# A change to a kernel

A Trainium2 kernel in raw Bass. Each change is traced through the code before it is run; then its result is given, and at the end why.

## The inputs

From the reference program:

~~~python
kernel_name = 'mk_early_fusion_embed_d1_tok_img1024_r4_794f15'
~~~

The reference program's inputs, by name, type and shape:

~~~text
x: float32 [16, 3, 96, 96]
x_txt: int32 [16, 32]
L0_tok_W: float32 [256, 768]
L0_tok_b: float32 [256]
L0_txt_weight_l: float32 [32000, 128]
L0_txt_weight_r: float32 [128, 256]
L0_attn_W_q: float32 [256, 1024]
L0_attn_W_k: float32 [256, 1024]
L0_attn_W_v: float32 [256, 1024]
L0_attn_W_gate: float32 [256, 1024]
L0_attn_b_gate: float32 [1024]
L0_attn_W_o: float32 [1024, 256]
L0_ffn_Wg: float32 [256, 8]
L0_ffn_W1: float32 [8, 256, 512]
L0_ffn_b1: float32 [8, 512]
L0_ffn_W2: float32 [8, 512, 256]
L0_ffn_b2: float32 [8, 256]
~~~

## The kernel

This version passes the check below. Parts that the changes do not touch are left out, as marked.

~~~python
from contextlib import ExitStack
import numpy as np
import concourse.bass as bass
from concourse import mybir
F32 = mybir.dt.float32
F32R = mybir.dt.float32r
I32 = mybir.dt.int32
U32 = mybir.dt.uint32
ALU = mybir.AluOpType
ACT = mybir.ActivationFunctionType
AX_X = mybir.AxisListType.X
P = 128
B, NP, NT = 16, 36, 32
T = NP + NT
TOK = B * T
# ... lines 16 to 20 left out
E, FH = 8, 512
DC, PC, FC = D // P, PD // P, FH // P
HALF = TOK // 2
# ... lines 24 to 35 left out
VT = -(-TOK // P)
VC = -(-VT // 2)
VTAIL = TOK - (VT - 1) * P
IT = HP // 2
def score_parts(g):
    end, at, parts = GT * (g + 1), 0, []
# ... lines 42 to 53 left out
RT = -(-TOK // P)
DUP = RT * P - TOK
PICKS = 2
A = PICKS * RT
NB = (PICKS * TOK - E) // P + E
BN = -(-TOK // P)
OPB = (0, 1, 2, 3, 5, 4)
OW = D + E
LG = slice(P, P + E)
# ... lines 63 to 68 left out
def build(nc, x_idx, patches, w_tok, b_tok, w_l, w_r, w_attn, w_v, w_o, w_ot, w_gate, w_1, w_2, b_1, b_2, out, xrows, yrows):
    with ExitStack() as ctx:
        def sem(name):
            return ctx.enter_context(nc.semaphore(name))
# ... lines 73 to 79 left out
        hT = sb("hT", [P, DC, TOK])
        at_xn = cursor[0]
        xnhi = sb("xnhi", [P, DC, TOK], F32R)
        xnlo = sb("xnlo", [P, DC, TOK], F32R)
        start_o = cursor[0]
        oT = sb("oT", [P, HP, TOK])
# ... lines 86 to 113 left out
        row_no = sb("row_no", [P, RT, PICKS])
# ... lines 115 to 117 left out
        topi = sb("topi", [P, RT, E], U32)
        swap = sb("swap", [P, RT, PICKS + 1])
# ... lines 120 to 125 left out
        before = sb("before", [P, E])
# ... lines 127 to 138 left out
        u_g = sb("u_g", [P, TOK])
        U = sb("U", [P, TOK])
        invU = sb("invU", [P, TOK])
        qraw = sb("qraw", [P, TOK])
        kU = [sb(f"kU{i}", [P, VT * P]) for i in range(2)]
        ln_end = cursor[0]
        qA = [sb(f"qA{i}", [P, TOK]) for i in range(2)]
# ... lines 146 to 182 left out
        rank_e = sb("rank_e", [P, 2 * PICKS, E], at=over)
        rank_f = sb("rank_f", [P, A], at=over)
        place_of = sb("place_of", [P, A], at=over)
        high = sb("high", [P, A], at=over)
        assert over[0] <= start_o
        over = [start_o]
        more = sb("more", [P, E, BN], at=over)
        base_e = sb("base_e", [P, A, E], at=over)
        base = sb("base", [P, A], at=over)
        border = sb("border", [P, A], at=over)
        in_block = sb("in_block", [P, A, NB], F32R, at=over)
        table = sb("table", [P, NB], at=over)
        token = sb("token", [P, NB], at=over)
        spare = sb("spare", [P, NB], at=over)
        gather_u = sb("gather_u", [P, NB], U32, at=over)
        scatter_u = sb("scatter_u", [P, NB], U32, at=over)
        passed = sb("passed", [P, NB, E], at=over)
        owner = sb("owner", [P, NB], at=over)
        owner_i = sb("owner_i", [P, NB], I32, at=over)
        xg = [sb(f"xg{i}", [P, D], at=over) for i in range(XG)]
        xthi = [sb(f"xthi{i}", [P, D], F32R, at=over) for i in range(2)]
        xtlo = [sb(f"xtlo{i}", [P, D], F32R, at=over) for i in range(2)]
        hb = [sb(f"hb{i}", [P, FH], at=over) for i in range(2)]
        hr = [sb(f"hr{i}", [P, FH], at=over) for i in range(2)]
        yb = [sb(f"yb{i}", [P, D], at=over) for i in range(NY)]
        assert over[0] <= end_o, (over[0], end_o)
        over = [start]
        gx = sb("gx", [P, DC, TOK], at=over)
        gq, ga, gsum, gprod = (sb(n, [P, TOK], at=over) for n in ("gq", "ga", "gsum", "gprod"))
        gk = [sb(f"gk{i}", [P, TOK], at=over) for i in range(2)]
        gv = [sb(f"gv{i}", [P, TOK], at=over) for i in range(2)]
        head_sum = sb("head_sum", [P, P], at=over)
        gw = sb("gw", [P, WG], at=over)
        gneg = sb("gneg", [P, 1], at=over)
        assert over[0] <= pb_end
        assert cursor[0] <= nc.sbuf_usable_end, cursor[0]
        ps = ctx.enter_context(nc.psum_tensor("ps", [P, 8, 512], F32))
        def slot(k, n=GT):
            return ps[:, 2 * k:2 * k + 2, 0:n]
        def half(t, c, lead=()):
            return t[(slice(None),) + lead + (slice(c * HALF, (c + 1) * HALF),)].rearrange(
                "p (j n) -> p j n", j=2)
        def banks(t):
            return t.rearrange("p (j n) -> p j n", j=2)
        wot = oT[:, 0:DC, 0:HP * P]
        def stream_tile(i):
            return oT[:, DC + i, 0:D]
        def tile_bank(r):
            return (0, 1, 2, 3, 5, 6, 7, 4, 5)[r]
        def tile_tokens(r):
            return P if r < VT - 1 else VTAIL
        def turned(r):
            return ps[:, tile_bank(r), D:2 * D].rearrange("p (m t) -> p m t", t=P)[:, :, 0:tile_tokens(r)]
        def tile_of(t, r):
            return t[:, :, r * P:r * P + tile_tokens(r)]
        def summed(r):
            return ps[:, OPB[r % len(OPB)], 0:2 * (P + E)].rearrange("p (c n) -> p c n", n=P + E)[:, :, 0:P]
        def gated(r):
            return ps[:, OPB[r % len(OPB)], LG]
        def sum_bank(r):
            return {1: 0, 3: 1, 5: 2, 7: 7}[r]
        def token0(r):
            return min(r * P, TOK - P)
        def last_group(r):
            return (token0(r) + P - 1) // GT
        s_idx_in, s_idx, s_gath = sem("s_idx_in"), sem("s_idx"), sem("s_gath")
        s_emb_in = [[sem(f"s_emb_in{c}{i}") for i in range(len(p))] for c, p in enumerate((PIECES, LATER))]
        s_wr, s_btok, s_wo, s_wg = sem("s_wr"), sem("s_btok"), sem("s_wo"), sem("s_wg")
        s_const = sem("s_const")
        s_gt_mm, s_gt = sem("s_gt_mm"), sem("s_gt")
        s_patch_mm, s_text_mm, s_emb, s_txt = sem("s_patch_mm"), sem("s_text_mm"), sem("s_emb"), sem("s_txt")
        s_hturn, s_mom1, s_std, s_shift1, s_xn, s_xturn = (
            sem(n) for n in ("s_hturn", "s_mom1", "s_std", "s_shift1", "s_xn", "s_xturn"))
        s_xnhi, s_xnlo, s_whi0 = sem("s_xnhi"), sem("s_xnlo"), sem("s_whi0")
        s_wload = [sem("s_wload0"), sem("s_wload1")]
        s_whi, s_wlo = sem("s_whi"), sem("s_wlo")
        s_proj, s_exp, s_u, s_scan, s_ku = sem("s_proj"), sem("s_exp"), sem("s_u"), sem("s_scan"), sem("s_ku")
        s_uok, s_qraw, s_a, s_qa = sem("s_uok"), sem("s_qraw"), sem("s_a"), sem("s_qa")
        s_vmm, s_vev, s_pmm, s_p, s_omm, s_o = (sem(n) for n in ("s_vmm", "s_vev", "s_pmm", "s_p", "s_omm", "s_o"))
        s_wv, s_wvhi, s_wvlo = sem("s_wv"), sem("s_wvhi"), sem("s_wvlo")
# ... lines 263 to 268 stand in the diff
        s_yin = [[sem(f"s_yin{i}{n}") for n in range(len(COMB))] for i in range(PICKS)]
        s_comb = sem("s_comb")
        s_weight, s_sum, s_summed = sem("s_weight"), sem("s_sum"), sem("s_summed")
        s_part = sem("s_part")
        s_scat = [sem(f"s_scat{i}") for i in range(NY)]
        s_prob, s_exps, s_share, s_place, s_entry, s_tabmm, s_owner, s_tab = (
            sem(n) for n in ("s_prob", "s_exps", "s_share", "s_place", "s_entry", "s_tabmm", "s_owner", "s_tab"))
        s_w1, s_w2, s_bias, s_w1hi, s_w1lo, s_xthi = (
            sem(n) for n in ("s_w1", "s_w2", "s_bias", "s_w1hi", "s_w1lo", "s_xthi"))
        s_gx = [sem(f"s_gx{i}") for i in range(XG)]
        s_tx, s_xt, s_up, s_hb, s_th, s_hr, s_dn, s_yb = (
            sem(n) for n in ("s_tx", "s_xt", "s_up", "s_hb", "s_th", "s_hr", "s_dn", "s_yb"))
        s_gw, s_gset, s_gproj, s_gread, s_gterm, s_gbc, s_gdone = (
            sem(n) for n in ("s_gw", "s_gset", "s_gproj", "s_gread", "s_gterm", "s_gbc", "s_gdone"))
        s_link, s_link2, s_first, s_causal = sem("s_link"), sem("s_link2"), sem("s_first"), sem("s_causal")
        block = ctx.enter_context(nc.Block())
        def early(n, count):
            return isinstance(n, int) and n < count
        def proj_done(hp, mat, c):
            return MATS * c + mat + 1 if early(hp, 1) else 2 * MATS * hp + 2 * mat + c + 1
        def proj_slot(hp, mat, c):
            return {GATE: 0, KEY: 1, QUERY: 3}[mat] if early(hp, 1) else c
        EVEN, ODD = {3: 0, 4: 1, 5: 2}, {3: 3, 5: 4}
        FIRST = {1: 0, 2: 1, 3: 2, 4: 3, 5: 4}
        def value_chunks(hp):
            if hp == 1:
                return FIRST
            return {} if hp // 2 + 1 >= IT else ODD if hp % 2 else EVEN
        @block.sync
        def _(sp):
            sp.dma_start(idx_i[:], x_idx).then_inc(s_idx_in, 16)
            for i, (k0, k1) in enumerate(PIECES):
                k = slice(k0, k1)
                sp.dma_start(wtok[:, k], w_tok[:, k]).then_inc(s_emb_in[0][i], 16)
                sp.dma_start(pt[:, 0, k], patches[0, :, k]).then_inc(s_emb_in[0][i], 16)
                if i == 1:
                    sp.dma_start(wg[:], w_gate).then_inc(s_wg, 16)
                if i == 2:
                    sp.dma_start(btok[:], b_tok).then_inc(s_btok, 16)
            for i, (k0, k1) in enumerate(LATER):
                sp.dma_start(pt[:, 1, k0:k1], patches[1, :, k0:k1]).then_inc(s_emb_in[1][i], 16)
                if i == 0:
                    sp.dma_start(wr[:], w_r).then_inc(s_wr, 16)
            sp.dma_start(wraw[0][:], w_attn[0, :, 0:WA + 1]).then_inc(s_wload[0], 16)
            sp.dma_start(wv[:], w_v[0]).then_inc(s_wv, 16)
            sp.dma_start(wraw[1][:], w_attn[1, :, 0:WA + 1]).then_inc(s_wload[1], 16)
            sp.dma_start(wot, w_ot).then_inc(s_wot, 16)
            for m in range(DC):
                o = m * (P + E)
                sp.dma_start(wo[:, :, o:o + P], w_o[:, :, m * P:(m + 1) * P]).then_inc(s_wo, 16)
            sp.dma_start(b1[:], b_1).then_inc(s_bias, 16)
            def load_value_weights(k):
                sp.wait_ge(s_wvlo, k)
                sp.dma_start(wv[:], w_v[k]).then_inc(s_wv, 16)
            load_value_weights(1)
            for hp in range(1, HP):
                if hp + 1 < HP:
                    sp.wait_ge(s_wlo, hp)
                    sp.wait_ge(s_whi, hp)
                    sp.dma_start(wraw[(hp + 1) % 2][:], w_attn[hp + 1, :, 0:WA + 1]).then_inc(s_wload[(hp + 1) % 2], 16)
                k = hp // 2 + 1
                if hp % 2 and k + 1 < IT:
                    load_value_weights(k + 1)
                for e in (hp - 1,) if hp < HP - 1 else (hp - 1, hp):
                    sp.dma_start(w1[:, e], w_1[:, e]).then_inc(s_w1, 16)
            sp.wait_ge(s_ok, 1)
            in_range = sp.value_load(ok_sum[0:1, 0:1], min_val=0, max_val=P)
            with sp.If(in_range < P):
                with sp.Fori(0, HP) as hp:
                    sp.wait_ge(s_gdone, hp + 1)
                    sp.dma_start(gw[:], w_attn[bass.ds(hp, 1)].rearrange("o p n -> (o p) n")
                                 ).then_inc(s_gw, 16)
            sp.wait_ge(s_way, 1)
            sp.wait_ge(s_o, 4 * HP)
            sp.dma_start(w2[:], w_2).then_inc(s_w2, 16)
            sp.dma_start(b2[:], b_2.to_broadcast([P, E * D])).then_inc(s_bias, 16)
            for r in range(RT):
                sp.wait_ge(s_norm, r + 1)
                p0 = DUP if r == RT - 1 else 0
                for i in range(PICKS):
                    at = i * TOK + token0(r)
                    sp.dma_start(xrows[at + p0:at + P], xrow[p0:P, r]).then_inc(s_xrows, 16)
            sp.wait_ge(s_xrows, 16 * PICKS * RT)
            for i in range(PICKS):
                for k in range(NY):
                    sp.wait_ge(s_scat[k], 16 * len(range(k, NB - 1 + i, NY)))
                for n, (r0, r1) in enumerate(COMB):
                    at = i * TOK + min(r0 * P, TOK - P)
# ... lines 357 to 359 left out
            for n, (r0, r1) in enumerate(COMB):
# ... lines 361 to 366 left out
                else:
                    sp.dma_start(out[r0 * P:TOK], yin[DUP:P, 1, r0]).then_inc(s_out, 16)
# ... lines 369 to 377 left out
        def _(pe):
# ... lines 379 to 491 left out
            def value_tiles(j, bank):
                for q in range(2 if j < VC - 1 else 1):
                    r = 2 * j + q
                    w = P if r < VT - 1 else VTAIL
                    tok = slice(r * P, r * P + w)
# ... lines 497 to 506 left out
            def pair_scores(a, par, g, bank=4):
# ... lines 508 to 511 left out
                for r, t0, t1, at in PARTS[g]:
                    for h in range(2):
                        k = slice(DK * h, DK * (h + 1))
# ... lines 515 to 517 left out
            def mix(a, par, g, bank=7):
# ... lines 519 to 525 left out
                for r, t0, t1, at in PARTS[g]:
                    for lo, hi in ((t0, min(new, t1)), (max(new, t0), t1)):
                        for h in range(2 if lo < hi else 0):
                            last = pe.matmul(ps[DK * h:DK * (h + 1), bank, lo - GT * g:hi - GT * g],
                                             vt[(a // 2) % 2][:, r, par * P + DK * h:par * P + DK * (h + 1)],
                                             pb[g % 2][:, h, at + lo - t0:at + hi - t0],
# ... lines 532 to 592 left out
            def out_part(r, a0, a1):
                tok, bank = slice(token0(r), token0(r) + P), OPB[r % len(OPB)]
# ... lines 595 to 642 left out
            with pe.If(in_range < P):
                for r in range(4):
                    tok = slice(token0(r), token0(r) + P)
# ... lines 646 to 650 left out
            def count(r):
# ... lines 652 to 656 left out
                lo = PICKS * r * E
                def add(matrix, moved, c0, c1, start, stop=False):
                    return pe.matmul(ps[:, 7, lo + c0 * E:lo + c1 * E], matrix[:], moved, start=start, stop=stop)
                def all_of(q, i, c0, c1, start=False, stop=False):
                    return add(ones_m, pick[:, q, i:i + 1].to_broadcast([P, c1 - c0, E]), c0, c1, start, stop)
                n = PICKS if r < RT - 1 else PICKS + 1
                if r > 0:
                    add(ones_m, prev[:, r:r + 1].to_broadcast([P, n, E]), 0, n, True)
                add(tri, pick[:, r], 0, PICKS, r == 0)
# ... lines 666 to 704 left out
            def up(b, par):
# ... lines 706 to 709 left out
                for m in range(DC):
                    hi, lo = (t[:, bass.ds(e, 1), m * FH:(m + 1) * FH].rearrange("p o n -> p (o n)")
                              for t in (w1hi, w1lo))
                    xhi, xlo = xthi[par][:, m * P:(m + 1) * P], xtlo[par][:, m * P:(m + 1) * P]
                    pe.matmul(ps[:, 1 + par, :], xlo, hi, start=(m == 0), stop=False)
                    pe.matmul(ps[:, 1 + par, :], xhi, lo, start=False, stop=False)
                    last = pe.matmul(ps[:, 1 + par, :], xhi, hi, start=False, stop=(m == DC - 1))
# ... lines 717 to 780 left out
        def _(act):
# ... lines 782 to 827 left out
            def evacuate_gate(hp, par, c):
                tok = slice(c * HALF, (c + 1) * HALF)
# ... lines 830 to 1001 left out
        def _(dve):
            links = [0]
            def link(ins):
                links[0] += 1
                ins.then_inc(s_link, 1)
                dve.wait_ge(s_link, links[0])
            dve.wait_ge(s_idx_in, 16)
            link(dve.tensor_copy(idx_f[:], idx_i[:]))
            link(dve.tensor_scalar(idx_n[:], idx_f[:], 0.0, float(VOCAB), ALU.is_lt, ALU.mult))
            link(dve.tensor_tensor(idx_f[:], idx_f[:], idx_n[:], ALU.add))
            dve.tensor_scalar(idx_u[:], idx_f[:], 0.0, float(VOCAB - 1), ALU.max, ALU.min).then_inc(s_idx, 1)
            dve.memset(u_ok[:], 1.0).then_inc(s_uok, 1)
            for i in range(2):
                dve.memset(kU[i][:, TOK:VT * P], 0.0)
                dve.memset(vt[i][VTAIL:P, VT - 1], 0.0)
            def centre_gate():
                dve.wait_ge(s_gmean, 1)
                dve.wait_ge(s_const, 5)
                for m in range(DC):
                    dve.tensor_copy(own[:, m, E * m:E * m + P], ident[:])
                    last = dve.tensor_tensor(own[:, m, P * (1 - m):P * (1 - m) + E], wg[:, m, :], ps[:, 6, 0:E], ALU.subtract)
                last.then_inc(s_own, 1)
            def take_moments_of(r):
                w = tile_tokens(r)
                dve.wait_ge(s_hturn, r + 1)
                link(dve.bn_stats(spread1[r % 2][0:w], ps[0:w, tile_bank(r), 0:D]))
                dve.bn_aggr(moments1[0:w, r], spread1[r % 2][0:w]).then_inc(s_mom1, 1)
            def scale_tiles(i):
# ... lines 1030 to 1032 left out
                link(dve.reciprocal(rstd1[0:w, r0:r1], std1[0:w, r0:r1]))
                dve.scalar_tensor_tensor(shift1[0:w, r0:r1], moments1[0:w, r0:r1, 0], -1.0, rstd1[0:w, r0:r1],
                                         ALU.mult, ALU.mult).then_inc(s_shift1, 1)
            def split_stream(r):
                dve.wait_ge(s_xnhi, r + 1)
                dve.tensor_tensor(tile_of(xnlo, r), turned(r), tile_of(xnhi, r).bitcast(F32), ALU.subtract
                                  ).then_inc(s_xnlo, 1)
            def scan(hp, c):
# ... lines 1041 to 1043 left out
                dve.tensor_tensor_scan(U[:, c * HALF:(c + 1) * HALF], u_g[:, c * HALF:(c + 1) * HALF], first[:],
                                       1.0, ALU.mult, ALU.add).then_inc(s_scan, 1)
            def decay_keys(hp, par, c):
# ... lines 1047 to 1050 left out
                dve.tensor_tensor(half(kU[par][:, 0:TOK], c), slot(proj_slot(hp, KEY, c)), half(U, c), ALU.mult).then_inc(s_ku, 1)
            def in_bounds(hp):
                dve.wait_ge(s_uok, hp + 1)
                dve.scalar_tensor_tensor(u_ok[:], U[:].rearrange("p (b t) -> p b t", t=T)[:, :, T - 1], U_LIMIT,
                                         u_ok[:], ALU.is_le, ALU.mult).then_inc(s_uok, 1)
# ... lines 1056 to 1100 left out
            split_stream(5)
            take_moments_of(8)
            scale_tiles(4)
            split_stream(6)
            split_stream(7)
            split_stream(8)
            dve.wait_ge(s_const, 6)
            dve.tensor_scalar(causal[:].bitcast(I32), causal[:], -1.0, None, ALU.mult)
            dve.wait_ge(s_first, 1)
            for c in range(2):
                scan(0, c)
                decay_keys(0, 0, c)
            in_bounds(0)
            for g in range(G):
                invert(0, g)
            for hp in range(1, HP):
                pair_step(hp, hp % 2)
            dve.wait_ge(s_uok, HP + 1)
            dve.tensor_reduce(ok_col[:], u_ok[:], AX_X, ALU.min).then_inc(s_okcol, 1)
            dve.wait_ge(s_okmm, 1)
            dve.tensor_copy(ok_sum[:], ps[0:1, 6, 0:1]).then_inc(s_ok, 1)
            for g in range(G):
                mask(HP - 1, g)
            dve.wait_ge(s_ok, 1)
            def general():
                dve.wait_ge(s_o, 4 * HP)
                dve.wait_ge(s_qa, 2 * HP)
                dve.tensor_tensor(gx[:], xnhi[:].bitcast(F32), xnlo[:].bitcast(F32), ALU.add)
                dve.memset(head_sum[:], 0.0)
                dve.drain()
                dve.memset(head_sum[0:DK, 0:DK], 1.0)
                dve.memset(head_sum[DK:P, DK:P], 1.0).then_inc(s_gread, 1)
                dve.drain().then_inc(s_gdone, 1)
                def by_batch(t):
                    return t[:].rearrange("p (b t) -> p b t", t=T)
                with dve.Fori(0, HP) as hp:
                    for i, dst in ((KEY, gk[0]), (QUERY, gq), (MATS, gv[0])):
                        dve.wait_ge(s_gproj, 4 * hp + i + 1)
                        for c in range(2):
                            last = dve.tensor_copy(half(dst, c), slot(c))
                        last.then_inc(s_gread, 1)
                    dve.tensor_scalar(ga[:], ga[:], 1.0, None, ALU.add)
                    dve.drain()
                    dve.reciprocal(ga[:], ga[:])
                    dve.memset(gsum[:], 0.0)
                    dve.drain()
                    with dve.Fori(0, T, 2) as d:
                        for i in range(2):
                            dve.tensor_tensor(gprod[:], gq[:], gk[i][:], ALU.mult).then_inc(s_gterm, 1)
                            dve.tensor_tensor(by_batch(gk[1 - i])[:, :, 1:T], by_batch(ga)[:, :, 1:T],
                                              by_batch(gk[i])[:, :, 0:T - 1], ALU.mult)
                            dve.memset(by_batch(gk[1 - i])[:, :, 0:1], 0.0)
                            dve.tensor_copy(by_batch(gv[1 - i])[:, :, 1:T], by_batch(gv[i])[:, :, 0:T - 1])
                            dve.memset(by_batch(gv[1 - i])[:, :, 0:1], 0.0)
                            dve.wait_ge(s_gbc, T * hp + d + i + 1)
                            for c in range(2):
                                dve.tensor_tensor(half(gprod, c), slot(c), half(gv[i], c), ALU.mult)
                            dve.drain()
                            dve.tensor_tensor(gsum[:], gsum[:], gprod[:], ALU.add)
                            dve.drain()
                    dve.tensor_copy(oT[:, bass.ds(hp, 1), :], gsum[:].unsqueeze(1))
                    dve.drain().then_inc(s_gdone, 1)
            in_range = dve.value_load(ok_sum[0:1, 0:1], min_val=0, max_val=P)
            with dve.If(in_range < P):
                general()
            dve.drain().then_inc(s_way, 1)
            def take_moments(r):
                dve.wait_ge(s_op, r + 1)
                link(dve.bn_stats(spread[r % 2][:], summed(r)))
                dve.bn_aggr(moments[:, r], spread[r % 2][:]).then_inc(s_mom, 1)
            def scale_of(r):
                dve.wait_ge(s_std2, r + 1)
                link(dve.reciprocal(rstd_r[:, r:r + 1], std[:, r:r + 1]))
                dve.wait_ge(s_mom, r + 1)
                dve.scalar_tensor_tensor(shift[:, r:r + 1], moments[:, r, 0:1], -1.0, rstd_r[:, r:r + 1],
                                         ALU.mult, ALU.mult).then_inc(s_shift, 1)
            def choose(r):
                dve.wait_ge(s_op, r + 1)
                link(dve.max(top[:, r, :], gated(r)))
                link(dve.max_index(topi[:, r, :], top[:, r, :], gated(r)))
# ... lines 1181 to 1186 stand in the diff
                if r == 0:
                    dve.tensor_tensor(prev[:, 1], picks[:, 0], picks[:, 1], ALU.add).then_inc(s_prev, 1)
                else:
                    link(dve.tensor_tensor(pair_e[:], picks[:, 0], picks[:, 1], ALU.add))
# ... lines 1191 to 1204 stand in the diff
                dve.wait_ge(s_pick, r + n)
                dve.tensor_tensor(rank_e[:, 0:PICKS * n], rank[:, a],
                                  pick[:, r:r + n].bitcast(F32).rearrange("p r i e -> p (r i) e"), ALU.mult
                                  ).then_inc(s_ranked, n)
                dve.wait_ge(s_ranked, r + n)
                link(dve.tensor_reduce(rank_f[:, a], rank_e[:, 0:PICKS * n], AX_X, ALU.add))
# ... lines 1211 to 1216 stand in the diff
                        dve.tensor_scalar(at_place[:, k, :], place[:], place_of[:, k:k + 1], row_no[:, q, i:i + 1],
                                          ALU.is_equal, ALU.mult).then_inc(s_place, 1)
            dve.wait_ge(s_const, 7)
            def tile(r):
# ... lines 1221 to 1245 stand in the diff
            link(dve.tensor_reduce(blocks[:, 1:1 + E], more[:], AX_X, ALU.add))
            link(dve.tensor_tensor_scan(before[:], ones_e[:], blocks[:, 0:E], 0.0, ALU.mult, ALU.add))
            find_places(RT - 1, 1)
            link(dve.tensor_tensor(base_e[:], before[:].unsqueeze(1).to_broadcast([P, A, E]),
                                   pick[:].bitcast(F32).rearrange("p r i e -> p (r i) e"), ALU.mult))
            link(dve.tensor_reduce(base[:], base_e[:], AX_X, ALU.add))
            link(dve.scalar_tensor_tensor(border[:], base[:], float(P), high[:], ALU.mult, ALU.add))
            for i in range(PICKS):
                a = slice(i * RT, (i + 1) * RT)
                dve.tensor_tensor(in_block[:, a], block_start[:].unsqueeze(1).to_broadcast([P, RT, NB]),
                                  border[:, a].unsqueeze(2).to_broadcast([P, RT, NB]), ALU.is_equal).then_inc(s_entry, 1)
            link(dve.tensor_tensor(passed[:], before[:].unsqueeze(1).to_broadcast([P, NB, E]), block_no[:], ALU.is_le))
            link(dve.tensor_reduce(owner[:], passed[:], AX_X, ALU.add))
            dve.tensor_scalar(owner_i[:], owner[:], -1.0, None, ALU.add).then_inc(s_owner, 1)
            dve.wait_ge(s_tabmm, 1)
            dve.tensor_scalar(gather_u[:], ps[:, 6, 0:NB], -1.0, 0.0, ALU.add, ALU.max).then_inc(s_tab, 1)
            link(dve.tensor_copy(table[:], ps[:, 6, 0:NB]))
            link(dve.tensor_scalar(spare[:], table[:], 0.5, 1.0, ALU.is_lt, ALU.mult))
            link(dve.scalar_tensor_tensor(spare[:], spare_no[:], 1.0, spare[:], ALU.add, ALU.mult))
            dve.scalar_tensor_tensor(scatter_u[:], table[:], -1.0, spare[:], ALU.add, ALU.add).then_inc(s_tab, 1)
            link(dve.tensor_tensor(low[:], top[:], top[:, :, 0:1].to_broadcast([P, RT, E]), ALU.subtract))
            dve.tensor_tensor(low[:], low[:], rstd_r[:].unsqueeze(2).to_broadcast([P, RT, E]), ALU.mult).then_inc(s_prob, 1)
            def weigh():
                dve.wait_ge(s_exps, 1)
                link(dve.tensor_reduce(rs[:, 0, :], pr[:], AX_X, ALU.add))
                link(dve.reciprocal(rs[:, 0, :], rs[:, 0, :]))
# ... lines 1272 to 1279 stand in the diff
                link(last)
                link(dve.tensor_tensor(share[:], split[:, 0], split[:, 1], ALU.add))
                link(dve.tensor_tensor(share[:], share[:],
                                       rs[:, 1, :].unsqueeze(2).to_broadcast([P, RT, PICKS]), ALU.mult))
                dve.memset(share[0:DUP, RT - 1, :], 0.0).then_inc(s_share, 1)
            def copy_x(b, par):
                dve.wait_ge(s_tx, b + 1)
                if not early(b, 2):
                    dve.wait_ge(s_up, b - 1)
                dve.tensor_copy(xthi[par][:], ps[:, 7 * par, 0:D]).then_inc(s_xthi, 1)
                dve.wait_ge(s_xthi, b + 1)
                dve.tensor_tensor(xtlo[par][:], ps[:, 7 * par, 0:D], xthi[par][:].bitcast(F32), ALU.subtract
                                  ).then_inc(s_xt, 1)
            def owner_of(b):
                at = owner_i[0:1, b:b + 1] if isinstance(b, int) else owner_i[0:1, bass.ds(b, 1)]
                return dve.value_load(at, min_val=0, max_val=E - 1)
            def copy_h(b, par):
                dve.wait_ge(s_up, b + 1)
                if not early(b, 2):
                    dve.wait_ge(s_th, b - 1)
                dve.tensor_copy(hb[par][:], ps[:, 1 + par, :]).then_inc(s_hb, 1)
            def add_b2(b, par):
                e = owner_of(b)
                dve.wait_ge(s_dn, b + 1)
                if b >= NY:
                    dve.wait_ge(s_scat[b % NY], 16 * (b // NY))
                dve.tensor_tensor(yb[b % NY][:], ps[:, 5 + par, 0:D],
                                  b2[:, bass.ds(e, 1), :].rearrange("p o n -> p (o n)"), ALU.add
                                  ).then_inc(s_yb, 1)
            def block_step(b, par):
                copy_h(b + 1, 1 - par)
                copy_x(b + 2, par)
                add_b2(b - 1, 1 - par)
            dve.wait_ge(s_owner, 1)
            dve.wait_ge(s_bias, 32)
            copy_x(0, 0)
            copy_x(1, 1)
            copy_h(0, 0)
            copy_h(1, 1)
            copy_x(2, 0)
            for b in range(1, NB - 2):
                block_step(b, b % 2)
                if b == 2:
                    weigh()
            copy_h(NB - 1, 1)
            add_b2(NB - 3, 1)
            add_b2(NB - 2, 0)
            add_b2(NB - 1, 1)
            dve.wait_ge(s_share, 1)
            for n, (r, _) in enumerate(COMB):
                dve.wait_ge(s_yin[0][n], 16)
                dve.scalar_tensor_tensor(yin[:, 0, r], yin[:, 0, r], share[:, r, 0:1], hrow[:, r],
                                         ALU.mult, ALU.add).then_inc(s_part, 1)
            for n, (r, _) in enumerate(COMB):
                dve.wait_ge(s_yin[1][n], 16)
                dve.wait_ge(s_part, n + 1)
                dve.scalar_tensor_tensor(yin[:, 1, r], yin[:, 1, r], share[:, r, 1:2], yin[:, 0, r],
                                         ALU.mult, ALU.add).then_inc(s_comb, 1)
        @block.gpsimd
        def _(pool):
            pool.memset(ident[:], 0.0).then_inc(s_const, 1)
            pool.memset(mean_w[:], 1.0 / D).then_inc(s_const, 1)
            pool.memset(eps[:], LN_EPS).then_inc(s_const, 1)
            pool.memset(ones[:], 1.0).then_inc(s_const, 1)
            pool.wait_ge(s_const, 4)
            pool.affine_select(out=ident[:], in_=ident[:], compare_op=ALU.not_equal, fill=1.0, base=0,
                               pattern=[[-1, P]], channel_multiplier=1).then_inc(s_const, 1)
            pool.wait_ge(s_idx, 1)
            for g in range(G):
                pool.indirect_dma_start(out=gath[:, g, :], out_offset=None, in_=w_l,
                                        in_offset=bass.IndirectOffsetOnAxis(ap=idx_u[:, g:g + 1], axis=0),
                                        bounds_check=VOCAB - 1).then_inc(s_gath, 16)
            pool.memset(first[:], 0.0)
            pool.memset(causal[:], 1.0).then_inc(s_link2, 1)
            pool.wait_ge(s_link2, 1)
            pool.memset(first[:].rearrange("p (b t) -> p b t", t=T)[:, :, 0:1], 1.0)
            def keep_from(t, pattern, base, step):
                return pool.affine_select(out=t, in_=t, compare_op=ALU.is_ge, fill=0.0, base=base, pattern=pattern,
                                          channel_multiplier=step)
            for g in range(G):
                for r, t0, t1, at in PARTS[g]:
                    last = keep_from(causal[:, PAT[g] + at:PAT[g] + at + t1 - t0], [[1, t1 - t0]], t0 - r * P, -1)
            last.then_inc(s_causal, 1)
            pool.wait_ge(s_causal, 1)
            for g in range(G):
                for r, t0, t1, at in PARTS[g][0:2]:
                    to = PAT[g] + at + t1 - t0
                    last = keep_from(causal[:, to - 2 * T:to].rearrange("p (b t) -> p b t", t=T),
                                     [[-T, 2], [0, T]], r * P - (t1 - 2 * T), 1)
            last.then_inc(s_const, 1)
            def split_pair(hp, par):
                if not early(hp, 1):
                    pool.wait_ge(s_whi, hp + 1)
                pool.tensor_tensor(wlo[par][:].rearrange("p a b n -> p (a b n)"), wraw[par][:, 0:WA],
                                   whi[par][:].bitcast(F32).rearrange("p a b n -> p (a b n)"), ALU.subtract
                                   ).then_inc(s_wlo, 1)
            def scale_q(hp, par):
                for c in range(2):
                    pool.wait_ge(s_qraw, 2 * hp + 1 + c)
                    pool.wait_ge(s_a, 4 * hp + 2 + 2 * c)
                    if c == 0 and not early(hp, 2):
                        pool.wait_ge(s_pmm, 4 * hp - 4)
                    tok = slice(c * HALF, (c + 1) * HALF)
                    pool.tensor_tensor(qA[par][:, tok], qraw[:, tok], invU[:, tok], ALU.mult).then_inc(s_qa, 1)
            def pair_step(hp, par, tail=False):
                if not tail:
                    split_pair(hp + 1, 1 - par)
                scale_q(hp, par)
            def split_values(k):
                pool.wait_ge(s_wvhi, k + 1)
                pool.tensor_tensor(wvlo[:], wv[:], wvhi[:].bitcast(F32), ALU.subtract).then_inc(s_wvlo, 1)
            pool.wait_ge(s_wload[0], 16)
            pool.tensor_copy(whi[0][:].rearrange("p a b n -> p (a b n)"), wraw[0][:, 0:WA]).then_inc(s_whi0, 1)
            pool.wait_ge(s_whi0, 1)
            split_pair(0, 0)
            pool.memset(u_g[:].rearrange("p (b t) -> p b t", t=T)[:, :, 0:1], 0.0).then_inc(s_first, 1)
            pool.wait_ge(s_wv, 16)
            pool.tensor_copy(wvhi[:], wv[:]).then_inc(s_wvhi, 1)
            split_values(0)
            def iota(t, pattern, base, step=0):
                return pool.iota(t, pattern=pattern, base=base, channel_multiplier=step,
                                 allow_small_or_imprecise_dtypes=True)
            iota(expert_no[:], [[0, RT], [0, PICKS], [1, E]], 0)
            iota(steps[:], [[0, E], [P, BN]], 0)
            iota(block_start[:], [[P, NB]], 0)
            iota(block_no[:], [[1, NB], [0, E]], 0)
            iota(place[:], [[1, P]], 0)
            iota(row_no[:, 0:RT - 1], [[P, RT - 1], [TOK, PICKS]], 1, 1)
            iota(row_no[:, RT - 1], [[TOK, PICKS]], TOK - P + 1, 1)
            iota(spare_no[:], [[P, NB]], PICKS * TOK, 1)
            pool.memset(ones_e[:], 1.0)
            pool.memset(blocks[:, 0:1], 0.0)
            pool.memset(ones_m[:].bitcast(F32), 1.0)
            pool.memset(tri[:].bitcast(F32), 1.0).then_inc(s_link2, 1)
            pool.wait_ge(s_link2, 2)
            pool.memset(steps[:, :, 0:1], -1.0)
            pool.memset(row_no[0:DUP, RT - 1], 0.0)
            pool.memset(swap[0:DUP, RT - 1], 0.0)
            pool.memset(expert_no[0:DUP, RT - 1], -1.0)
            pool.affine_select(out=tri[:], in_=tri[:], compare_op=ALU.is_gt, fill=0.0, base=0,
                               pattern=[[1, P]], channel_multiplier=-1).then_inc(s_const, 1)
            split_pair(1, 1)
            split_values(1)
            scale_q(0, 0)
            for hp in range(1, HP):
                if hp % 2 == 0 and hp // 2 + 1 < IT:
                    split_values(hp // 2 + 1)
                pair_step(hp, hp % 2, tail=hp == HP - 1)
            pool.wait_ge(s_w1, 16 * E)
# ... lines 1429 to 1434 stand in the diff
                pool.indirect_dma_start(out=xg[b % XG][:], out_offset=None, in_=xrows,
                                        in_offset=bass.IndirectOffsetOnAxis(ap=gather_u[:, b:b + 1], axis=0),
                                        bounds_check=PICKS * TOK - 1).then_inc(s_gx[b % XG], 16)
            def scatter(b):
                pool.wait_ge(s_yb, b + 1)
                pool.indirect_dma_start(out=yrows,
                                        out_offset=bass.IndirectOffsetOnAxis(ap=scatter_u[:, b:b + 1], axis=0),
                                        in_=yb[b % NY][:], in_offset=None, bounds_check=PICKS * TOK + NB * P - 1
                                        ).then_inc(s_scat[b % NY], 16)
            pool.wait_ge(s_tab, 1)
            pool.wait_ge(s_xrows, 16 * PICKS * RT)
            for b in range(XG + 2):
                gather(b)
            pool.wait_ge(s_tab, 2)
            for b in range(NB):
                if b + XG + 2 < NB:
                    gather(b + XG + 2)
                scatter(b)
def kernel(x, x_txt, L0_tok_W, L0_tok_b, L0_txt_weight_l, L0_txt_weight_r, L0_attn_W_q, L0_attn_W_k, L0_attn_W_v,
           L0_attn_W_gate, L0_attn_b_gate, L0_attn_W_o, L0_ffn_Wg, L0_ffn_W1, L0_ffn_b1, L0_ffn_W2, L0_ffn_b2):
    import concourse.bacc as bacc
    from concourse.bass_utils import run_bass_kernel_spmd as run
    a = np.asarray
    c = np.ascontiguousarray
    runs = a(x).transpose(0, 2, 1, 3).reshape(2, HB * NP, PC, P)
    def rows(w, n):
        w = a(w)
        return w.reshape(n, P, w.shape[-1]).transpose(1, 0, 2)
    mats = [a(w).reshape(DC, P, HP, P).transpose(2, 1, 0, 3).reshape(HP, P, DC * P)
            for w in (L0_attn_W_gate, L0_attn_W_k, L0_attn_W_q, L0_attn_W_v)]
    mats.insert(MATS, a(L0_attn_b_gate).reshape(HP, P, 1))
    arrays = {
        "x_idx": c(a(x_txt).reshape(G, P).T),
        "patches": c(runs.transpose(0, 3, 2, 1)),
        "w_tok": c(rows(a(L0_tok_W).T, PC)),
        "b_tok": c(a(L0_tok_b).reshape(DC, P).T),
        "w_l": c(a(L0_txt_weight_l)),
        "w_r": c(a(L0_txt_weight_r)),
        "w_attn": np.concatenate(mats, axis=2),
        "w_v": c(a(L0_attn_W_v).reshape(DC, P, IT, VW).transpose(2, 1, 0, 3)),
        "w_o": c(rows(L0_attn_W_o, HP)),
        "w_ot": c(rows(a(L0_attn_W_o).T, DC)),
        "w_gate": c(rows(L0_ffn_Wg, DC)),
        "w_1": c(a(L0_ffn_W1).reshape(E, DC, P, FH).transpose(2, 0, 1, 3).reshape(P, E, WF)),
        "w_2": c(a(L0_ffn_W2).reshape(E, FC, P, D).transpose(2, 0, 1, 3).reshape(P, E, WF)),
        "b_1": c(a(L0_ffn_b1).reshape(E, FC, P).transpose(2, 0, 1)),
        "b_2": a(L0_ffn_b2).reshape(1, E * D),
    }
    nc = bacc.Bacc("TRN2", target_bir_lowering=False, num_devices=1)
    ins = {n: nc.dram_tensor(n, v.shape, mybir.dt.from_np(v.dtype), kind="ExternalInput").ap()
           for n, v in arrays.items()}
    out = nc.dram_tensor("out", (TOK, D), F32, kind="ExternalOutput").ap()
    xrows = nc.dram_tensor("xrows", (PICKS * TOK, D), F32, kind="Internal").ap()
    yrows = nc.dram_tensor("yrows", (PICKS * TOK + NB * P, D), F32, kind="Internal").ap()
    build(nc, **ins, out=out, xrows=xrows, yrows=yrows)
    got = run(nc, [arrays], core_ids=[0]).results[0]["out"]
    return got.reshape(B, T, D)
~~~

## The check

Each version is built for the chip and then run in the instruction-level simulator with its race detector on. The run must end, and the outputs must be finite and agree with the reference within bounds. A version can fail by a data race, a semaphore race, a deadlock, NaN or inf, wrong values, a read of memory that it has not written, or a refusal by the build. The simulator fills memory that was never written with NaN and refuses most reads of bytes that still belong to an earlier tile.

## Change 1, to the kernel above

~~~diff
--- before.py
+++ after.py
@@ -263,6 +263,7 @@
         s_okcol, s_okmm, s_ok, s_way = sem("s_okcol"), sem("s_okmm"), sem("s_ok"), sem("s_way")
         s_op, s_mom, s_std2, s_shift, s_norm, s_hrow = (
             sem(n) for n in ("s_op", "s_mom", "s_std2", "s_shift", "s_norm", "s_hrow"))
+        s_rows, s_swap, s_above = sem("s_rows"), sem("s_swap"), sem("s_above")
         s_pick, s_prev, s_count, s_ranked = (sem(n) for n in ("s_pick", "s_prev", "s_count", "s_ranked"))
         s_wot, s_gmean, s_own, s_wogmm, s_wog = (sem(n) for n in ("s_wot", "s_gmean", "s_own", "s_wogmm", "s_wog"))
         s_xrows, s_out = sem("s_xrows"), sem("s_out")
@@ -1181,6 +1182,9 @@
                 dve.tensor_tensor(pick[:, r], expert_no[:, r],
                                   topi[:, r, 0:PICKS].unsqueeze(2).to_broadcast([P, PICKS, E]), ALU.is_equal
                                   ).then_inc(s_pick, 1)
+            def compare(r):
+                lo = DUP if r == RT - 1 else 0
+                dve.tensor_tensor(swap[lo:P, r, 1:2], topi[lo:P, r, 0:1], topi[lo:P, r, 1:2], ALU.is_gt).then_inc(s_above, 1)
             def add_up(r):
                 dve.wait_ge(s_pick, r + 1)
                 picks = pick[:, r].bitcast(F32)
@@ -1191,14 +1195,6 @@
                     dve.wait_ge(s_prev, r)
                     dve.tensor_tensor(prev[:, r + 1], prev[:, r].bitcast(F32), pair_e[:], ALU.add).then_inc(s_prev, 1)
             rank = ps[:, 7, 0:A * E].rearrange("p (a e) -> p a e", e=E)
-            def order_rows(r, n):
-                for q0, q1, p0 in ((r, min(r + n, RT - 1), 0), (max(r, RT - 1), r + n, DUP)):
-                    if q0 < q1:
-                        link(dve.tensor_tensor(swap[p0:P, q0:q1, 1], topi[p0:P, q0:q1, 0], topi[p0:P, q0:q1, 1], ALU.is_gt))
-                        dve.scalar_tensor_tensor(row_no[p0:P, q0:q1, 0], swap[p0:P, q0:q1, 1], float(TOK),
-                                                 row_no[p0:P, q0:q1, 0], ALU.mult, ALU.add)
-                        link(dve.scalar_tensor_tensor(row_no[p0:P, q0:q1, 1], swap[p0:P, q0:q1, 1], -float(TOK),
-                                                      row_no[p0:P, q0:q1, 1], ALU.mult, ALU.add))
             def find_places(r, n):
                 a = slice(PICKS * r, PICKS * (r + n))
                 dve.wait_ge(s_count, r + n)
@@ -1211,6 +1207,7 @@
                 link(dve.tensor_scalar(high[:, a], rank_f[:, a], 0.5 - P / 2, P * 1.5 * 2.0 ** 23, ALU.add, ALU.add))
                 link(dve.tensor_scalar(high[:, a], high[:, a], P * 1.5 * 2.0 ** 23, None, ALU.subtract))
                 link(dve.tensor_tensor(place_of[:, a], rank_f[:, a], high[:, a], ALU.subtract))
+                dve.wait_ge(s_rows, r + n)
                 for q in range(r, r + n):
                     for i in range(PICKS):
                         k = PICKS * q + i
@@ -1221,25 +1218,23 @@
                 take_moments(r)
                 choose(r)
                 scale_of(r)
+                compare(r)
                 if r < RT - 1:
                     add_up(r)
             for r in range(4):
                 tile(r)
-            order_rows(0, 4)
             find_places(0, 2)
             tile(4)
             find_places(2, 2)
             tile(5)
             tile(6)
-            order_rows(4, 2)
             find_places(4, 2)
             tile(7)
-            order_rows(6, 2)
             find_places(6, 2)
             choose(RT - 1)
+            compare(RT - 1)
             take_moments(RT - 1)
             scale_of(RT - 1)
-            order_rows(RT - 1, 1)
             total = ps[:, 7, A * E:(A + 1) * E].unsqueeze(2).to_broadcast([P, E, BN])
             dve.wait_ge(s_count, RT)
             link(dve.tensor_tensor(more[:], total, steps[:], ALU.is_gt))
@@ -1272,8 +1267,7 @@
                 link(dve.tensor_tensor(pr[:], pr[:], rs[:, 0, :].unsqueeze(2).to_broadcast([P, RT, E]), ALU.mult))
                 link(dve.tensor_tensor(rs[:, 1, :], pr[:, :, 0], pr[:, :, 1], ALU.add))
                 link(dve.reciprocal(rs[:, 1, :], rs[:, 1, :]))
-                dve.tensor_scalar(swap[:, :, 0], swap[:, :, 1], -1.0, 1.0, ALU.mult, ALU.add)
-                link(dve.tensor_scalar(swap[:, :, 2], swap[:, :, 1], -1.0, 1.0, ALU.mult, ALU.add))
+                dve.wait_ge(s_swap, 2 * ((RT + 1) // 2))
                 for i in range(PICKS):
                     last = dve.tensor_tensor(split[:, i], pr[:, :, i:i + 1].to_broadcast([P, RT, PICKS]),
                                              swap[:, :, i:i + PICKS], ALU.mult)
@@ -1429,6 +1423,18 @@
             for e in range(E):
                 pool.wait_ge(s_w1hi, e + 1)
                 pool.tensor_tensor(w1lo[:, e], w1[:, e], w1hi[:, e].bitcast(F32), ALU.subtract).then_inc(s_w1lo, 1)
+            def order_rows(r, n):
+                a = slice(r, r + n)
+                pool.wait_ge(s_above, r + n)
+                pool.tensor_scalar(swap[:, a, 0], swap[:, a, 1], float(TOK), None, ALU.mult).then_inc(s_swap, 1)
+                pool.wait_ge(s_swap, 2 * (r // 2) + 1)
+                pool.tensor_tensor(row_no[:, a, 0], row_no[:, a, 0], swap[:, a, 0], ALU.add)
+                pool.tensor_tensor(row_no[:, a, 1], row_no[:, a, 1], swap[:, a, 0], ALU.subtract).then_inc(s_rows, n)
+                pool.wait_ge(s_rows, r + n)
+                pool.tensor_scalar(swap[:, a, 0], swap[:, a, 1], -1.0, 1.0, ALU.mult, ALU.add)
+                pool.tensor_scalar(swap[:, a, 2], swap[:, a, 1], -1.0, 1.0, ALU.mult, ALU.add).then_inc(s_swap, 1)
+            for r in range(0, RT, 2):
+                order_rows(r, min(2, RT - r))
             def gather(b):
                 if b >= XG:
                     pool.wait_ge(s_tx, b - XG + 1)
~~~

### Trace

1. The diff, hunk by hunk.
- New semaphores `s_rows, s_swap, s_above`.
- New DVE `compare(r)`: writes `swap[lo:P, r, 1:2]` from `topi`, increments `s_above`.
- DVE `order_rows` is removed. It wrote `swap[..,1]` and `row_no` and had three links or fewer per call.
- `find_places` gains `dve.wait_ge(s_rows, r + n)` before the `at_place` loop.
- `tile` and the tail call `compare`; the `order_rows` calls go.
- `weigh` loses its two writes of `swap[:, :, 0]` and `swap[:, :, 2]` and gains `dve.wait_ge(s_swap, 2 * ((RT + 1) // 2))`.
- Pool gains `order_rows`, after the `w1lo` loop and before the gathers.

2. Constants. TOK = 16 * 68 = 1088, RT = 9, DUP = 9 * 128 - 1088 = 64. `for r in range(0, RT, 2)` gives (0,2), (2,2), (4,2), (6,2), (8,1).

3. Do the counts reach the waits? `s_above` rises by one per `compare`: eight in `tile` plus `compare(RT - 1)`, so 9. Pool waits for 2, 4, 6, 8, 9. `s_rows` rises by n: 2, 4, 6, 8, 9. `find_places` waits for 2, 4, 6, 8, 9 with calls (0,2), (2,2), (4,2), (6,2), (8,1). `s_swap` rises twice per call: 1, 2, then 3, 4, up to 9, 10. The inner wait `2 * (r // 2) + 1` is 1, 3, 5, 7, 9. `weigh` waits for 2 * 5 = 10. All match. Each semaphore has one incrementing engine, so no foreign increment can meet a wait.

4. Does `compare` read finished data? `choose` ends its index step with `link(dve.max_index(topi[:, r, :], ...))`, which waits for completion. For r = 8 the partitions are 64 to 127 for all three operands: one start quadrant, so the Vector hang rule about two SBUF inputs does not apply. The operation and dtypes are those of the removed line, with a one-wide slice.

5. Who writes `swap[0:64, 8, 1]` before Pool reads it for r = 8? The line `pool.memset(swap[0:DUP, RT - 1], 0.0)` writes all three columns. Is that write ordered before Pool's own read? The later `affine_select` increments `s_const` to 7, DVE does `dve.wait_ge(s_const, 7)` before any `tile`, then `compare` increments `s_above`, on which Pool waits. The Trainium skill's GPSIMD page says consecutive Pool instructions are no barrier between Q7 cores, yet each core serves its own 16 partitions in order; an increment fires when all eight have finished, so the chain through `s_const` also covers the memsets in front. The `row_no` iotas and memset are covered by the same chain.

6. Pool hazards inside `order_rows`, first trip. `swap[:, 0:2, 0]` is written with `s_swap` to 1 and Pool waits for 1. The add on `row_no[.., 0]` and the subtract on `row_no[.., 1]` touch different columns and only read `swap`. Does the subtract's increment speak for the add? Both run on Pool, every core takes its share of the add first, and completion needs all cores, so yes. Then `pool.wait_ge(s_rows, 2)` stands before `swap[:, a, 0]` is overwritten with 1 - s, so both reads of the temporary are over. The column 2 write is disjoint from it, and its increment covers both final writes.

7. Middle trip r = 4: DVE may be writing `swap[:, 6, 1]` while Pool works on rows 4 and 5. In elements per partition, Pool touches 12 to 17 and DVE 19. Even the bounding ranges are disjoint. Last trip: row 8, elements 24 to 26, after `s_above` 9, when no `compare` remains.

8. Are values kept? Before, `row_no[.., 0]` gained swap * 1088 and `row_no[.., 1]` lost it; now the same, in exact small fp32 integers. On duplicate rows swap is 0 and `row_no` stays 0, although the operation now covers all partitions. `weigh` reads columns `i:i+2`, that is (1-s, s) and (s, 1-s), as before. The duplicate rows are still zeroed by `dve.memset(share[0:DUP, RT - 1, :], 0.0)`.

9. Does DVE see `swap[.., 1]`, its own unlinked write, in `weigh`? The `compare` increment is waited on by Pool, whose `s_swap` 10 DVE waits on. Ordered. The `at_place` operations read `row_no[:, q, i:i+1]` after `s_rows`, and `row_no` is not written afterwards for those rows.

10. Removed links: did they order something else? `pick` has its own waits on `s_pick`. `spread[r % 2]` is reused two tiles later, with the links of `choose` and `scale_of` between. `pair_e` is reused after the next tile's links. `rank_f`, `high` and `place_of` keep their own links. `top` and `topi` are per row. Nothing loses its wait.

11. Legality on Pool: all operands are fp32 SBUF, none in PSUM. Strides of 3 and 2 elements cost time only. An increment of n already occurs with `s_ranked`.

12. Can Pool and DVE wait on each other? Pool reaches `order_rows` after `pool.wait_ge(s_w1hi, e + 1)` for e up to 7. DVE now stops in `find_places(0, 2)`, before `tile(4)`, until Pool gets there. A cycle would need the `w1hi` producer to depend on DVE work from tile 4 on. That producer does not appear on DVE's printed stream in this stretch; its lines are left out, so this cannot be closed. What is printed is that SP loads each `w1[:, e]` in the attention loop, long before the tiles, so the inputs are early. After `order_rows` Pool needs `s_tab`, which DVE sets later with no further call on Pool except rows already served.

13. Weighing. No race, count fault or value change appears on the printed lines. The riskiest new access is DVE's pointer-scalar read of `row_no` while Pool rewrites it, closed by `dve.wait_ge(s_rows, r + n)`. The remaining exposure is a deadlock through the unseen `s_w1hi` producer. The forecast is that the version passes.

Verdict before the run: it passes the check (chance of passing: 77 in 100).

### Result

The version passed the check. It also gave the right result on a Trainium2 chip.

## Why change 1 passed

A near version failed with a data race:

~~~text
RaceCondition: Serialization hazard (Pool instruction with Q7 core 4 reading SBUF partitions 64-79 then Pool instruction with Q7 core 0 reading SBUF partitions 64-79): the earlier instruction is Pool instruction #113 and engine Pool is only synchronized with Pool instructions through #111 when the current instruction issues; two Q7 cores both reading, or both writing, the same 16 SBUF partitions at the same time can corrupt data and hang the Pool engine (seen on trn2 hardware). Make the Pool engine wait for the earlier instruction's completion before it issues the current one.
Earlier instruction:
[cut]
~~~

From that version to this one:

~~~diff
--- before.py
+++ after.py
@@ -1425,14 +1425,13 @@
                 pool.tensor_tensor(w1lo[:, e], w1[:, e], w1hi[:, e].bitcast(F32), ALU.subtract).then_inc(s_w1lo, 1)
             def order_rows(r, n):
-                lo, hi = (DUP, P) if r == RT - 1 else (0, P)
                 a = slice(r, r + n)
                 pool.wait_ge(s_above, r + n)
-                pool.tensor_scalar(swap[lo:hi, a, 0], swap[lo:hi, a, 1], float(TOK), None, ALU.mult).then_inc(s_swap, 1)
+                pool.tensor_scalar(swap[:, a, 0], swap[:, a, 1], float(TOK), None, ALU.mult).then_inc(s_swap, 1)
                 pool.wait_ge(s_swap, 2 * (r // 2) + 1)
-                pool.tensor_tensor(row_no[lo:hi, a, 0], row_no[lo:hi, a, 0], swap[lo:hi, a, 0], ALU.add)
-                pool.tensor_tensor(row_no[lo:hi, a, 1], row_no[lo:hi, a, 1], swap[lo:hi, a, 0], ALU.subtract).then_inc(s_rows, n)
+                pool.tensor_tensor(row_no[:, a, 0], row_no[:, a, 0], swap[:, a, 0], ALU.add)
+                pool.tensor_tensor(row_no[:, a, 1], row_no[:, a, 1], swap[:, a, 0], ALU.subtract).then_inc(s_rows, n)
                 pool.wait_ge(s_rows, r + n)
-                pool.tensor_scalar(swap[lo:hi, a, 0], swap[lo:hi, a, 1], -1.0, 1.0, ALU.mult, ALU.add)
-                pool.tensor_scalar(swap[lo:hi, a, 2], swap[lo:hi, a, 1], -1.0, 1.0, ALU.mult, ALU.add).then_inc(s_swap, 1)
+                pool.tensor_scalar(swap[:, a, 0], swap[:, a, 1], -1.0, 1.0, ALU.mult, ALU.add)
+                pool.tensor_scalar(swap[:, a, 2], swap[:, a, 1], -1.0, 1.0, ALU.mult, ALU.add).then_inc(s_swap, 1)
             for r in range(0, RT, 2):
                 order_rows(r, min(2, RT - r))
~~~

The easy place to break is Pool's last `order_rows` call, (8,1). Row 8 is real only on partitions 64 to 127, which invites a slice from `DUP`. This version writes `swap[:, a, 0]` and `row_no[:, a, 0]`, so every operand starts at partition 0, and core 4 serves partitions 64-79 in every call.

The near version started that one call at 64. Q7 cores count from the operand's start partition, so core 0 then read 64-79. The message names core 4 of #113 against core 0, with Pool synchronized only through #111. Likely #111 is the subtract of call (6,2), #113 is the write of `swap[:, a, 2]`, and the reader is the first `tensor_scalar` of call (8,1). That reader waits only on `s_above` 9; DVE reaches `compare(RT - 1)` after `dve.wait_ge(s_rows, r + n)` at 8, which covers the subtract but not the two writes behind it.

The rule about two cores on the same 16 partitions comes from the message. With start 0 throughout, successive calls keep each partition on one core, and they touch different rows of `swap` and `row_no`, so the missing wait between calls is harmless. Full width is safe because `pool.memset(swap[0:DUP, RT - 1], 0.0)` fills the lower rows, so `row_no` there stays 0.

The trace in hindsight. Step 3's counts, recounted as `s_above` 9, `s_rows` 9 and `s_swap` 10, decided the ordering between DVE and Pool, and step 6's waits the ordering inside each Pool call; step 5 showed that the newly covered partitions are written first.

The trace used the fixed core map ("each core serves its own 16 partitions in order") without asking whether every operand starts at 0, and step 13 put the greatest risk on DVE's read of `row_no`. So the risk shown by the near version stayed unexamined, although step 8 noted the full width.

Step 12 left the producer of `s_w1hi` open, since its lines are left out. The run ended, so no deadlock occurred there.

To carry over. When work on part of the partitions moves to Pool, compare the start partition of each instruction with that of unfinished Pool instructions before it: a changed start can put another Q7 core on the same 16 partitions, and where both cores read or both write them, that needs a completion wait or an explicit drain.
